# A change to a kernel

A Trainium2 kernel in Tile for eight cores. Each change is traced through the code before it is run; then its result is given, and at the end why.

## The inputs

From the reference program:

~~~python
kernel_name = 'mk_adaln_d1_jaxref_r8_f9248b'
_drawn_inputs = setup_float32
def setup_float32(seed: int=0):
    np.random.seed(seed)
    _w = jnp.asarray
    def _L0_attn_setup():
        import jax, jax.numpy as jnp
        import numpy as np
        D_MODEL, D_QKV, N_HEADS = (128, 64, 16)
        key = jax.random.key(0)
        k_x, k_qkv, k_out = jax.random.split(key, 3)
        X = jax.random.normal(k_x, (2, 256, D_MODEL), dtype=jnp.float32)
        W_qkv = jax.random.normal(k_qkv, (D_MODEL, 3 * D_QKV * N_HEADS), dtype=jnp.float32) * D_MODEL ** (-0.5)
        W_out = jax.random.normal(k_out, (D_QKV * N_HEADS, D_MODEL), dtype=jnp.float32) * (D_QKV * N_HEADS) ** (-0.5)
        return {'X': X, 'W_qkv': W_qkv, 'W_out': W_out}
    _L0_attn_in = _L0_attn_setup()
    def _L0_ffn_setup():
        import jax, jax.numpy as jnp
        import numpy as np
        E = 8
        TOP_K = 2
        DIM = 128
        HID = 256
        key = jax.random.key(0)
        k1, k2, k3, k4, k5 = jax.random.split(key, 5)
        s = 0.02
        x = jax.random.normal(k1, (2, 256, DIM), dtype=jnp.float32)
        Wg = jax.random.normal(k2, (DIM, E), dtype=jnp.float32) * s
        W1 = jax.random.normal(k3, (E, DIM, HID), dtype=jnp.float32) * s
        W2 = jax.random.normal(k4, (E, DIM, HID), dtype=jnp.float32) * s
        W3 = jax.random.normal(k5, (E, HID, DIM), dtype=jnp.float32) * s
        return {'x': x, 'Wg': Wg, 'W1': W1, 'W2': W2, 'W3': W3}
    _L0_ffn_in = _L0_ffn_setup()
    _L0_c = _w((lambda *s: np.random.randn(*s).astype(np.float32) * 0.05)(1, 128))
    _L0_wmod = _w((lambda *s: np.random.randn(*s).astype(np.float32) * 0.05)(128, 6 * 128) * 128 ** (-0.5))
    _d = {'L0_attn_X': _L0_attn_in['X'], 'L0_attn_W_qkv': _L0_attn_in['W_qkv'], 'L0_attn_W_out': _L0_attn_in['W_out'], 'L0_ffn_Wg': _L0_ffn_in['Wg'], 'L0_ffn_W1': _L0_ffn_in['W1'], 'L0_ffn_W2': _L0_ffn_in['W2'], 'L0_ffn_W3': _L0_ffn_in['W3'], 'L0_c': _L0_c, 'L0_wmod': _L0_wmod}
    _x0 = _d['L0_attn_X']
    _d['L0_attn_X'] = jax.random.normal(jax.random.fold_in(jax.random.key(0), 1), (1, 2048, 128), dtype=_x0.dtype)
    del _x0
    return _d
def setup_float32(seed=0):
    import zlib
    import numpy as np
    out = dict(_drawn_inputs(seed))
    spreads = {}
    factors = {'L0_ffn_Wg': 8.0, 'L0_ffn_W1': 8.0, 'L0_ffn_W2': 8.0, 'L0_ffn_W3': 8.0}
    for name, (base, spread) in spreads.items():
        noise = np.random.default_rng([zlib.crc32(name.encode()), seed]).standard_normal(out[name].shape)
        drawn = base * np.exp(spread * noise) if base else spread * noise
        out[name] = jnp.asarray(drawn.astype(out[name].dtype))
    for name, factor in factors.items():
        out[name] = (out[name] * factor).astype(out[name].dtype)
    return out
def setup_inputs():
    return {k: jnp.asarray(v).astype(jnp.bfloat16) for k, v in setup_float32(0).items()}
~~~

## The kernel

This version passes the check below. Lines that stand in the diff are not repeated here, as marked.

~~~python
import math
from concourse import mybir, bass
from concourse.kernels.custom_comms.mesh import tile_mesh_allgather_device, tile_mesh_alltoall_device
F32 = mybir.dt.float32
BF16 = mybir.dt.bfloat16
U32 = mybir.dt.uint32
AF = mybir.ActivationFunctionType
ALU = mybir.AluOpType
ET = mybir.EngineType
GROUPS = [list(range(8))]
# ... lines 11 to 16 stand in the diff
    return {"L0_attn_W_qkv": (None, ("core_a", "core_b", "hbm"))}
def kernel(tc, ins, outs):
    nc = tc.nc
    x, wqkv, wout = ins["L0_attn_X"], ins["L0_attn_W_qkv"], ins["L0_attn_W_out"]
    wg, w1, w2, w3 = ins["L0_ffn_Wg"], ins["L0_ffn_W1"], ins["L0_ffn_W2"], ins["L0_ffn_W3"]
    c, wmod = ins["L0_c"], ins["L0_wmod"]
    out = outs[0]
    xv = x[:].rearrange("b (p t) d -> p (b t) d", t=16)
    xh = x[:].rearrange("b (h p t) d -> (b h) p t d", h=2, t=16)
# ... lines 26 to 33 stand in the diff
        manual.__enter__()
        x_sb = cst.tile([128, 6, 128], BF16, name="x_sb")
        w_sb = cst.tile([128, 384], BF16, name="w_sb")
        c_col = cst.tile([128, 1], BF16, name="c_col")
        wm_sb = cst.tile([128, 768], BF16, name="wm_sb")
        wo_sb = cst.tile([128, 8, 128], BF16, name="wo_sb")
        wg_sb = cst.tile([128, 8], BF16, name="wg_sb")
        w1_sb = cst.tile([128, 8, 256], BF16, name="w1_sb")
        w2_sb = cst.tile([128, 8, 256], BF16, name="w2_sb")
        w3_sb = cst.tile([128, 16, 128], BF16, name="w3_sb")
        xo_sb = cst.tile([T, NB, 128], BF16, name="xo_sb")
        nc.scalar.dma_start(out=c_col[:], in_=c[:].rearrange("a p -> p a"))
        nc.sync.dma_start(out=x_sb[:, 0:4, :], in_=xv[:, 0:4, :])
        pid = nc.sync.partition_id()
        nc.sync.dma_start(out=x_sb[:, 4:6, :], in_=xv[:, bass.ds(pid * 2, 2), :])
        nc.scalar.dma_start(out=w_sb[:], in_=wqkv[:, :])
        nc.sync.dma_start(out=wm_sb[:], in_=wmod[:, :])
        def late_loads(after):
            first = nc.sync.dma_start(out=wo_sb[:], in_=wout[:, :].rearrange("(r p) d -> p r d", p=128))
            tc.add_manual_dep(first.ins, after.ins.name, mybir.DependencyInfo(mybir.DependencyClass.Sync, mybir.DependencyReason.DATA),
                              reason="the exchange of the normalised tokens goes first")
            nc.sync.dma_start(out=w3_sb[:], in_=w3[:].rearrange("e (b p) d -> p (e b) d", p=128))
            nc.sync.dma_start(out=wg_sb[:], in_=wg[:, :])
            nc.sync.dma_start(out=w1_sb[:], in_=w1[:].rearrange("e d h -> d e h"))
            nc.sync.dma_start(out=w2_sb[:], in_=w2[:].rearrange("e d h -> d e h"))
            half, ti = pid // 4, pid % 4
            for b in range(NB):
                nc.sync.dma_start(out=xo_sb[:, b:b + 1, :],
                                  in_=xh[bass.ds(half, 1), :, bass.ds(ti + 4 * b, 1), :].rearrange("h p t d -> (h p) t d"))
        ident_f = cst.tile([128, 128], F32, name="ident_f")
        ident = cst.tile([128, 128], BF16, name="ident")
        epsc = cst.tile([128, 1], F32, name="epsc")
        mhalf = cst.tile([128, 4], F32, name="mhalf")
        iota8 = cst.tile([128, 8], F32, name="iota8")
        v_aug = cst.tile([128, 16, 2, 65], BF16, name="v_aug")
        nc.gpsimd.memset(epsc[:], 1e-5)
        for idt in (ident, ident_f):
            nc.gpsimd.memset(idt[:], 0.0)
            nc.gpsimd.affine_select(out=idt[:], in_=idt[:], compare_op=ALU.not_equal, fill=1.0,
                                    base=0, pattern=[[-1, 128]], channel_multiplier=1)
        nc.gpsimd.memset(mhalf[:], -0.5)
        nc.gpsimd.memset(v_aug[:, :, :, 64:65], 1.0)
        for e in range(8):
            nc.gpsimd.memset(iota8[:, e:e + 1], float(e))
        ones = cst.tile([T, 128], BF16, name="ones")
        nc.gpsimd.memset(ones[:], 1.0)
        onef = cst.tile([128, 1], F32, name="onef")
        nc.gpsimd.memset(onef[:], 1.0)
        warm = cst.tile([128, 128], BF16, name="warm")
        nc.vector.memset(warm[:], 0.0)
        qT = cst.tile([128, 2048], BF16, name="qT")
        kT = cst.tile([128, 2048], BF16, name="kT")
        hT0 = cst.tile([128, 512], BF16, name="hT0")
        hTo = cst.tile([128, 256], BF16, name="hTo")
        hTg = cst.tile([128, 8, 256], BF16, name="hTg")
        hn = cst.tile([128, 6, 128], BF16, name="hn")
        st = cst.tile([128, 6, 6], F32, name="st")
        mv = cst.tile([128, 6, 2], F32, name="mv")
        rs = cst.tile([128, 6], F32, name="rs")
        ec = cst.tile([128, 1], F32, name="ec")
        sc = cst.tile([128, 1], BF16, name="sc")
        modc = cst.tile([128, 6], F32, name="modc")
        opc = cst.tile([128, 6], F32, name="opc")
        wq = cst.tile([128, 3, 128], BF16, name="wq")
        nmr = cst.tile([128, 1], F32, name="nmr")
        nc.gpsimd.tensor_copy(out=wq[:], in_=w_sb[:].rearrange("p (m t) -> p t m", t=3))
        def stats(t):
            nc.vector.bn_stats(out=st[:, t, :], in_=x_sb[:, t, :])
        def aggr(t):
            nc.vector.bn_aggr(out=mv[:, t, :], in_=st[:, t, :])
        def normalize(t, eng):
            eng.tensor_scalar(out=hn[:, t, :], in0=x_sb[:, t, :], scalar1=mv[:, t, 0:1], scalar2=rs[:, t:t + 1],
                              op0=ALU.subtract, op1=ALU.mult)
        def transposes(dst, ts, warm_after=0):
            ps_t = psm.tile([128, 512], BF16, name="ps_t", tag="m")
            for i, t in enumerate(ts):
                nc.tensor.transpose(out=ps_t[:, i * 128:(i + 1) * 128], in_=hn[:, t, :], identity=ident[:])
                keep_warm(warm_after)
            return lambda: nc.vector.tensor_scalar(out=dst, in0=ps_t[:, 0:128 * len(ts)], scalar1=opc[:, 1:2], scalar2=modc[:, 0:1],
                                                   op0=ALU.mult, op1=ALU.add)
        def hT(g):
            return hT0[:] if g == 0 else hTg[:, 2 * g:2 * g + 2, :].rearrange("p r t -> p (r t)")
        def proj(t, g, pool=psm, tag="m"):
            ps = pool.tile([128, 512], F32, name="ps_p", tag=tag)
            nc.tensor.matmul(out=ps[:], lhsT=wq[:, t, :], rhs=hT(g), start=True, stop=True)
            return ps
        def proj_v(g):
            ps_v = psm.tile([128, 4, 128], F32, name="ps_v", tag="m")
# ... lines 122 to 131 stand in the diff
            return last
        nc.scalar.preload_act_table_set("natural_log_exp_and_others")
        nc.scalar.activation(out=ec[:], in_=c_col[:], func=AF.Exp, scale=-1.0)
        keep_warm(WARM[0])
        for t in range(4):
            stats(t)
            if t:
                aggr(t - 1)
        aggr(3)
        nc.scalar.activation(out=rs[:, 0:4], in_=mv[:, 0:4, 1], func=AF.Ln, bias=epsc[:])
        nc.scalar.activation(out=rs[:, 0:4], in_=rs[:, 0:4], func=AF.Exp, scale=-0.5)
        nc.vector.tensor_scalar(out=ec[:], in0=ec[:], scalar1=1.0, scalar2=None, op0=ALU.add)
        stats(4)
        nc.vector.reciprocal(out=ec[:], in_=ec[:])
        stats(5)
        nc.vector.tensor_tensor(out=sc[:], in0=ec[:], in1=c_col[:], op=ALU.mult)
        aggr(4)
        aggr(5)
        nc.gpsimd.tensor_scalar(out=rs[:, 4:6], in0=mv[:, 4:6, 1], scalar1=1e-5, scalar2=None, op0=ALU.add)
        nc.gpsimd.tensor_tensor(out=rs[:, 4:6], in0=rs[:, 4:6], in1=mhalf[:, 0:2], op=ALU.pow)
        ps_mod = psm.tile([128, 512], F32, name="ps_mod", tag="m")
        for j in (1, 0, 2, 3, 4, 5):
            nc.tensor.matmul(out=ps_mod[:, j:j + 1], lhsT=wm_sb[:, j * 128:(j + 1) * 128], rhs=sc[:], start=True, stop=True)
        nc.vector.scalar_tensor_tensor(out=nmr[:], in0=mv[:, 3, 0:1], scalar=-1.0, in1=rs[:, 3:4], op0=ALU.mult, op1=ALU.mult)
        normalize(0, nc.vector)
        normalize(1, nc.vector)
        nc.scalar.activation(out=hn[:, 3, :], in_=x_sb[:, 3, :], func=AF.Identity, scale=rs[:, 3:4], bias=nmr[:])
        nc.scalar.preload_act_table_set("exp_and_others")
        nc.vector.tensor_scalar(out=opc[:], in0=ps_mod[:, 0:6], scalar1=1.0, scalar2=None, op0=ALU.add)
        nc.vector.tensor_copy(out=modc[:], in_=ps_mod[:, 0:6])
        normalize(2, nc.vector)
        evac_a = transposes(hT0[:, 0:256], (0, 1), WARM[1])
        evac_a()
# ... lines 165 to 224 stand in the diff
        def ln2(qb):
            recv = recvs[qb]
            ps_o = psm.tile([128, 512], F32, name="ps_wo", tag="m")
            for r in range(8):
                nc.tensor.matmul(out=ps_o[0:T, 0:128], lhsT=recv[:, r, :], rhs=wo[:, r, :], start=(r == 0), stop=(r == 7))
            x2 = wrk.tile([T, 128], F32, name="x2", tag="x2")
            nc.vector.tensor_tensor(out=x2[:], in0=ps_o[0:T, 0:128], in1=xo_sb[:, qb, :], op=ALU.add)
            st2 = wrk.tile([T, 6], F32, name="st2", tag="st2")
            mv2 = wrk.tile([T, 2], F32, name="mv2", tag="mv2")
            rs2 = wrk.tile([T, 2], F32, name="rs2", tag="rs2")
            nc.vector.bn_stats(out=st2[:], in_=x2[:])
            nc.vector.bn_aggr(out=mv2[:], in_=st2[:])
            nc.vector.tensor_scalar(out=rs2[:, 0:1], in0=mv2[:, 1:2], scalar1=1e-5, scalar2=None, op0=ALU.add)
            nc.gpsimd.tensor_tensor(out=rs2[:, 1:2], in0=rs2[:, 0:1], in1=mhalf[0:T, 0:1], op=ALU.pow)
            h2 = wrk.tile([T, 128], F32, name="h2", tag="h2")
            nc.vector.tensor_scalar(out=h2[:], in0=x2[:], scalar1=mv2[:, 0:1], scalar2=rs2[:, 1:2], op0=ALU.subtract, op1=ALU.mult)
            return x2, h2
        def ffn_mm(ps, w, q, h2b):
            for e in range(4):
                for j in range(2):
                    nc.tensor.matmul(out=ps[:, e, j, :], lhsT=w[:, 4 * q + e, j * 128:(j + 1) * 128], rhs=h2b[:], start=True, stop=True)
        def top2(h2f, half):
            ps_l = psm.tile([128, 512], F32, name="ps_l", tag="m")
            nc.tensor.matmul(out=ps_l[0:T, 0:8], lhsT=h2f[:], rhs=wgf[:], start=True, stop=True)
            mx = wrk.tile([T, 8], F32, name="mx", tag="mx")
            ix = wrk.tile([T, 8], U32, name="ix", tag="ix")
            dd = wrk.tile([T, 2], F32, name="dd", tag="dd")
            oh = wrk.tile([T, 4, 8], F32, name="oh", tag="oh")
            lg = ps_l[0:T, 0:8]
            nc.vector.max(out=mx[:], in_=lg)
            nc.vector.tensor_tensor(out=dd[:, 0:1], in0=mx[:, 0:1], in1=mx[:, 1:2], op=ALU.subtract)
            nc.vector.max_index(out=ix[:], in_max=mx[:], in_values=lg)
            for j in range(2):
                nc.vector.tensor_scalar(out=oh[:, j, :], in0=iota8[0:T, :], scalar1=ix[:, j:j + 1], scalar2=half, op0=ALU.is_equal, op1=ALU.mult)
            nc.vector.tensor_tensor(out=oh[:, 2, :], in0=oh[:, 0, :], in1=oh[:, 1, :], op=ALU.subtract)
            nc.vector.tensor_tensor(out=oh[:, 3, :], in0=oh[:, 0, :], in1=oh[:, 1, :], op=ALU.add)
            return oh, dd
        def combine(oh, dd, fill=None):
            cw = wrk.tile([T, 8], BF16, name="cw", tag="cw")
            dg = wrk.tile([T, T, 8], BF16, name="dg", tag="dg")
            nc.vector.scalar_tensor_tensor(out=cw[:], in0=oh[:, 2, :], scalar=dd[:, 1:2], in1=oh[:, 3, :], op0=ALU.mult, op1=ALU.add)
            nc.vector.tensor_tensor(out=dg[:], in0=id8[:], in1=cw[:].unsqueeze(1).to_broadcast([T, T, 8]), op=ALU.mult)
            return dg
        def spread(dg):
            ps_c = psm.tile([128, T, 8], F32, name="ps_c", tag="m")
            nc.tensor.matmul(out=ps_c[:].rearrange("p t e -> p (t e)"), lhsT=ones[:], rhs=dg[:].rearrange("p t e -> p (t e)"), start=True, stop=True)
            return ps_c
        def weigh(acts, ps_c, q):
            nc.vector.tensor_tensor(out=acts[:, 4 * q:4 * q + 4], in0=acts[:, 4 * q:4 * q + 4],
                                    in1=ps_c[:, :, 4 * q:4 * q + 4].rearrange("p t e -> p e t").unsqueeze(2).to_broadcast([128, 4, 2, T]), op=ALU.mult)
        def h2_tiles():
            return (wrk.tile([128, T], F32, name="h2f", tag="h2f"), wrk.tile([128, T], BF16, name="h2b", tag="h2b"),
                    wrk.tile([128, 8, 2, T], BF16, name="acts", tag="acts"))
        def post(qb, out, sfx=""):
            x2, h2 = ln2(qb)
            yield
            h2f, h2b, acts = h2_tiles()
            ps_h = psm.tile([128, 512], F32, name="ps_h", tag="m")
            nc.tensor.transpose(out=ps_h[:, 0:T], in_=h2[:], identity=ident_f[0:T, 0:T])
            nc.vector.tensor_scalar(out=h2f[:], in0=ps_h[:, 0:T], scalar1=opc[:, 4:5], scalar2=modc[:, 3:4], op0=ALU.mult, op1=ALU.add)
            nc.vector.tensor_copy(out=h2b[:], in_=h2f[:])
            yield
            oh, dd = top2(h2f, 0.25)
            for q in range(2):
                ph = psm.tile([128, 4, 2, T], F32, name="ps_hh", tag="m")
                ffn_mm(ph, w1_sb, q, h2b)
                yield
                pg = psm.tile([128, 4, 2, T], F32, name="ps_gg", tag="m")
                ffn_mm(pg, w2_sb, q, h2b)
                yield
                th = wrk.tile([128, 4, 2, T], BF16, name="th", tag="th")
                hm = wrk.tile([128, 4, 2, T], BF16, name="hm", tag="hm")
                nc.scalar.activation(out=th[:], in_=ph[:], func=AF.Tanh, scale=0.5)
                if q == 0:
                    nc.scalar.activation(out=dd[:, 1:2], in_=dd[:, 0:1], func=AF.Tanh, scale=0.5)
                nc.vector.scalar_tensor_tensor(out=hm[:], in0=th[:], scalar=1.0, in1=ph[:], op0=ALU.add, op1=ALU.mult)
                nc.vector.tensor_tensor(out=acts[:, 4 * q:4 * q + 4], in0=pg[:], in1=hm[:], op=ALU.mult)
                if q == 0:
                    dg = combine(oh, dd)
                yield
            ps_c = spread(dg)
            for q in range(2):
                weigh(acts, ps_c, q)
            yield
            ps_y = psm.tile([128, 512], F32, name="ps_y", tag="m")
            for k in range(16):
                nc.tensor.matmul(out=ps_y[:, 0:T], lhsT=w3g[:, k, :], rhs=acts[:, k // 2, k % 2, :], start=(k == 0), stop=(k == 15))
            yT = wrk.tile([128, T], F32, name="yT", tag="yT")
            nc.vector.tensor_copy(out=yT[:], in_=ps_y[:, 0:T])
            yield
            ps_z = psm.tile([128, 512], F32, name="ps_z", tag="m")
            nc.tensor.transpose(out=ps_z[0:T, 0:128], in_=yT[:], identity=ident_f[:])
            res = wrk.tile([T, 128], BF16, name="res", tag="res")
            nc.vector.tensor_tensor(out=res[:], in0=ps_z[0:T, 0:128], in1=x2[:], op=ALU.add)
            out(qb, res, sfx)
        def post_tail(qb, flag_sum, flag_test):
            keep_warm(TAIL_WARM[0])
            x2, h2 = ln2(qb)
            keep_warm(TAIL_WARM[1])
            h2f, h2b, acts = h2_tiles()
            ps_h = psm.tile([128, 512], F32, name="ps_h", tag="m")
            nc.tensor.transpose(out=ps_h[:, 0:T], in_=h2[:], identity=ident_f[0:T, 0:T])
            ps_h2 = psm.tile([128, 512], F32, name="ps_h2", tag="m")
            nc.tensor.transpose(out=ps_h2[:, 0:T], in_=h2[:], identity=ident_f[0:T, 0:T])
# ... lines 329 to 337 stand in the diff
            cwb = wrk.tile([128, 8, T], BF16, name="cwb", tag="cwb")
            nc.scalar.activation(out=dd[:, 1:2], in_=dd[:, 0:1], func=AF.Tanh, scale=0.5)
            ffn_mm(h0, w1_sb, 0, h2b)
            nc.scalar.activation(out=hh[:, 0:4], in_=h0[:], func=AF.Silu)
            ffn_mm(h1, w1_sb, 1, h2b)
# ... lines 343 to 356 stand in the diff
            flag_test(ps_f)
            ps_y = psm.tile([128, 512], F32, name="ps_y", tag="m")
            for k in range(16):
                nc.tensor.matmul(out=ps_y[0:T, 0:128], lhsT=acts[:, k // 2, k % 2, :], rhs=w3g[:, k, :], start=(k == 0), stop=(k == 15))
            res = wrk.tile([T, 128], BF16, name="res", tag="res")
            nc.vector.tensor_tensor(out=res[:], in0=ps_y[0:T, 0:128], in1=x2[:], op=ALU.add)
            return res
        def store(qb):
            nc.sync.dma_start(out=outv[:, 4 * qb:4 * qb + 4, :].rearrange("(h p) t d -> p h (t d)", h=2),
                              in_=fins[qb][:].rearrange("p (h t) d -> p h (t d)", h=2))
        emit_s(0)
        emit_s(1)
        proj_v(0)
        gab = cst.tile([128, 2, 128], F32, name="gab")
        wo = cst.tile([128, 8, 128], BF16, name="wo")
        w3g = cst.tile([128, 16, 128], BF16, name="w3g")
        wgf = cst.tile([128, 8], F32, name="wgf")
        id8 = cst.tile([T, T, 8], BF16, name="id8")
        def q_rest(g):
            ps = proj(0, g)
            nc.vector.tensor_copy(out=qT[:, 512 * g:512 * g + 512], in_=ps[:])
        def gates():
            scb = cst.tile([128, 128], BF16, name="scb")
            gsg = cst.tile([128, 2, 128], F32, name="gsg")
            glo = cst.tile([128, 2, 128], F32, name="glo")
            nc.vector.tensor_copy(out=scb[:], in_=sc[:].to_broadcast([128, 128]))
            ps_g = psm.tile([128, 2, 128], F32, name="ps_g", tag="m")
            nc.tensor.matmul(out=ps_g[:, 0, :], lhsT=scb[:], rhs=wm_sb[:, 256:384], start=True, stop=True)
            nc.tensor.matmul(out=ps_g[:, 1, :], lhsT=scb[:], rhs=wm_sb[:, 640:768], start=True, stop=True)
            nc.vector.tensor_copy(out=gsg[:], in_=ps_g[:])
            nc.vector.tensor_scalar(out=gab[:], in0=gsg[:], scalar1=0.25, scalar2=None, op0=ALU.max)
            nc.vector.scalar_tensor_tensor(out=gab[:], in0=gsg[:], scalar=0.0, in1=gab[:], op0=ALU.is_ge, op1=ALU.mult)
            nc.vector.tensor_scalar(out=glo[:], in0=gsg[:], scalar1=-0.25, scalar2=None, op0=ALU.min)
            nc.vector.scalar_tensor_tensor(out=glo[:], in0=gsg[:], scalar=0.0, in1=glo[:], op0=ALU.is_lt, op1=ALU.mult)
            nc.vector.tensor_tensor(out=gab[:], in0=gab[:], in1=glo[:], op=ALU.add)
            nc.gpsimd.tensor_tensor(out=wo[:], in0=wo_sb[:], in1=gab[:, 0:1, :].to_broadcast([128, 8, 128]), op=ALU.mult)
            nc.gpsimd.tensor_tensor(out=w3g[:], in0=w3_sb[:], in1=gab[:, 1:2, :].to_broadcast([128, 16, 128]), op=ALU.mult)
            nc.gpsimd.tensor_copy(out=id8[:], in_=ident[0:T, 0:T].unsqueeze(2).to_broadcast([T, T, 8]))
            nc.vector.tensor_copy(out=wgf[:], in_=wg_sb[:])
        def project(g):
            k = k_evac(proj(1, g), g, (0, 128, 512))
            if g == 1:
# ... lines 399 to 416 stand in the diff
            held.append(res)
        def step(b):
# ... lines 419 to 448 stand in the diff
        cnts = cst.tile([128, 8, 1], F32, name="cnts")
        rdf = rd[:].rearrange("p b h i -> p (b h i)")
        nc.vector.tensor_scalar(out=oks[:, 0, :], in0=rdf, scalar1=RD_LO, scalar2=None, op0=ALU.is_ge)
        nc.vector.scalar_tensor_tensor(out=oks[:, 1, :], in0=rdf, scalar=RD_HI, in1=oks[:, 0, :], op0=ALU.is_le, op1=ALU.mult)
# ... lines 453 to 459 stand in the diff
            cc.wait_inc(ag, n1, acquire=[fins[last - 1][:]])
            cc.wait_inc(agc, n2, acquire=[cnts[:]])
        store(last - 1)
        tot = cst.tile([1, 1], F32, name="tot")
        bad = cst.tile([1, 1], mybir.dt.int32, name="bad")
        def flag_sum():
            ps_f = psm.tile([128, 512], F32, name="ps_f", tag="m")
            nc.tensor.matmul(out=ps_f[0:1, 0:8], lhsT=onef[:], rhs=cnts[:].rearrange("p r f -> p (r f)"), start=True, stop=True)
            return ps_f
        def flag_test(ps_f):
            nc.vector.tensor_reduce(out=tot[:], in_=ps_f[0:1, 0:8], axis=mybir.AxisListType.X, op=ALU.add)
# ... lines 471 to 478 stand in the diff
            for qb in range(NB):
                att = wrk.tile([128, 4, 2, 64], BF16, name="att_m", tag="att")
# ... lines 481 to 487 stand in the diff
                        pt = wrk.tile([128, 16, 128], BF16, name="pt", tag="pt")
                        for j in range(4):
# ... lines 490 to 512 stand in the diff
~~~

## The check

Each version is built for the chip and then run in the instruction-level simulator with its race detector on. The run must end, and the outputs must be finite and agree with the reference within bounds. A version can fail by a data race, a semaphore race, a deadlock, NaN or inf, wrong values, a read of memory that it has not written, or a refusal by the build. The simulator fills memory that was never written with NaN and refuses most reads of bytes that still belong to an earlier tile. Tile gives a tile its slot at its first write; tiles of one tag take their slots in the order in which the code first writes them, while other ready work may be reordered; a deadlock over slots is found when the kernel is built.

## Change 1, to the kernel above

~~~diff
--- before.py
+++ after.py
@@ -11,6 +11,8 @@
 NB = 4
 RD_LO, RD_HI = math.exp(-60.0), math.exp(40.0)
 T = 64
+SUBS = 8
+SIZES = [3, 2] * 25 + [2, 1]
 WARM = (36, 2, 3, 6)
 TAIL_WARM = (22, 24, 14, 12)
 def input_shard_spec():
@@ -26,8 +28,9 @@
     outv = out[:].rearrange("b (p t) d -> p (b t) d", t=16)
     with tc.sbuf_pool(name="cst", bufs=1) as cst, \
          tc.sbuf_pool(name="wrk", bufs=2) as wrk, \
-         tc.sbuf_pool(name="pp", bufs=4) as pp, \
-         tc.psum_pool(name="pss", bufs=2) as pss, \
+         tc.sbuf_pool(name="pp", bufs=9) as pp, \
+         tc.psum_pool(name="psa", bufs=1) as psa, \
+         tc.psum_pool(name="psb", bufs=1) as psb, \
          tc.psum_pool(name="pso", bufs=1) as pso, \
          tc.psum_pool(name="psm", bufs=2) as psm:
         manual = tc.manual_schedule(engines={ET.PE, ET.Activation, ET.DVE, ET.SP})
@@ -122,10 +125,10 @@
             for i in range(4):
                 nc.tensor.matmul(out=ps_v[:, i, :], lhsT=hT(g)[:, i * 128:(i + 1) * 128], rhs=wq[:, 2, :], start=True, stop=True)
             nc.vector.tensor_copy(out=v_aug[:, 4 * g:4 * g + 4, :, 0:64], in_=ps_v[:].rearrange("p i (h d) -> p i h d", h=2))
-        ps_w = pss.tile([128, 2, 512], F32, name="ps_w", tag="s")
-        def keep_warm(n):
+        ps_w = psa.tile([128, 3, 512], F32, name="ps_w", tag="sa")
+        def keep_warm(n, dst=None):
             for _ in range(n):
-                nc.tensor.matmul(out=ps_w[:, 0, 0:128], lhsT=warm[:], rhs=warm[:], start=True, stop=True)
+                nc.tensor.matmul(out=ps_w[:, 0, 0:128] if dst is None else dst, lhsT=warm[:], rhs=warm[:], start=True, stop=True)
         def k_evac(ps, g, cuts=(0, 512)):
             for lo, hi in zip(cuts, cuts[1:]):
                 last = nc.vector.tensor_copy(out=kT[:, 512 * g + lo:512 * g + hi], in_=ps[:, lo:hi])
@@ -165,60 +168,87 @@
         evac_b = transposes(hT0[:, 256:512], (2, 3), WARM[1])
         evac_b()
         keep_warm(WARM[2])
-        ps_q = proj(0, 0, pso, "o0")
-        ps_k = proj(1, 0, pso, "o1")
+        ps_q = proj(0, 0, pso, "o")
+        ps_k = proj(1, 0)
         normalize(4, nc.vector)
         normalize(5, nc.vector)
         evac_o = transposes(hTo[:], (4, 5))
         keep_warm(WARM[3])
-        nc.scalar.activation(out=qT[:, 0:512], in_=ps_q[:], func=AF.Copy)
-        k_evac(ps_k, 0, (0, 128))
+        nc.scalar.activation(out=qT[:, 0:256], in_=ps_q[:, 0:256], func=AF.Copy)
+        nc.scalar.activation(out=qT[:, 256:512], in_=ps_q[:, 256:512], func=AF.Copy)
+        k_evac(ps_k, 0, (0, 384))
         evac_o()
         tile_mesh_allgather_device(tc, hTg[:], hTo[:], "R p f -> S p R f", replica_groups=GROUPS)
-        k_evac(ps_k, 0, (128, 512))
+        k_evac(ps_k, 0, (384, 512))
+        order = [(sb, kt) for lo, hi in ((0, 4), (4, 8), (8, 16)) for sb in (0, 1) for kt in range(lo, hi)]
+        order += [(sb, kt) for sb in range(2, SUBS) for kt in range(16)]
+        units, k = [], 0
+        for n in SIZES:
+            units.append(order[k:k + n])
+            k += n
+        COLS = {(0, 0): 0, (0, 1): 512, (1, 0): 256, (1, 1): 768, (2, 0): 1024, (2, 1): 1280}
+        SEQ = {1: ((0, 0), (0, 1)), 2: ((0, 0), (0, 1), (1, 0), (1, 1)),
+               3: ((0, 0), (0, 1), (2, 0), (1, 1), (1, 0), (2, 1))}
+        s_t, p_t, where = {}, {}, {}
+        def emit_s(u):
+            n = len(units[u])
+            s = psa.tile([128, 3 * 512], F32, name="s", tag="sa") if u % 2 == 0 else psb.tile([128, 2 * 512], F32, name="s", tag="sb")
+            s_t[u] = s
+            for i, h in SEQ[n]:
+                sb, kt = units[u][i]
+                o = COLS[i, h]
+                nc.tensor.matmul(out=s[:, o:o + 256], lhsT=kT[64 * h:64 * h + 64, kt * 128:(kt + 1) * 128],
+                                 rhs=qT[64 * h:64 * h + 64, sb * 256:sb * 256 + 256], start=True, stop=True)
+        def emit_exp(u):
+            n = len(units[u])
+            s = s_t.pop(u)
+            p = pp.tile([128, 3 * 512], BF16, name="p", tag="p")
+            for i, it in enumerate(units[u]):
+                where[it] = (p, i)
+            if n == 1:
+                dst, src = (t[:, 0:1024].rearrange("p (b c) -> p b c", b=2)[:, :, 0:256] for t in (p, s))
+            else:
+                dst, src = p[:, 0:512 * n], s[:, 0:512 * n]
+            nc.scalar.activation(out=dst, in_=src, func=AF.Exp, scale=0.125)
         po = {}
-        s_t = {}
-        p_t = {}
-        def emit_s(u):
-            qb, kt = divmod(u, 16)
-            s = pss.tile([128, 2, 512], F32, name="s", tag="s")
-            s_t[u] = s
-            for h in range(2):
-                nc.tensor.matmul(out=s[:, h, :], lhsT=kT[64 * h:64 * h + 64, kt * 128:(kt + 1) * 128],
-                                 rhs=qT[64 * h:64 * h + 64, qb * 512:qb * 512 + 512], start=True, stop=True)
-        def emit_exp(u):
-            p = pp.tile([128, 2, 512], BF16, name="p", tag="p")
-            p_t[u] = p
-            nc.scalar.activation(out=p[:], in_=s_t.pop(u)[:], func=AF.Exp, scale=0.125)
-        def emit_pv(u):
-            qb, kt = divmod(u, 16)
-            if kt == 0:
-                po[qb] = [pso.tile([128, 4, 65], F32, name=f"po{h}", tag=f"o{h}") for h in range(2)]
-            p = p_t.pop(u)
-            for h in range(2):
-                for i in range(4):
-                    nc.tensor.matmul(out=po[qb][h][:, i, :], lhsT=p[:, h, i * 128:(i + 1) * 128], rhs=v_aug[:, kt, h, :],
-                                     start=(kt == 0 and i == 0), stop=(kt == 15), skip_group_check=True)
-        rd = cst.tile([128, NB, 2, 4], F32, name="rd")
-        def norm_block(qb):
-            att = wrk.tile([128, 4, 2, 64], BF16, name="att", tag="att")
-            for h in range(2):
-                nc.vector.reciprocal(out=rd[:, qb, h, :], in_=po[qb][h][:, :, 64])
-            for h in range(2):
-                nc.vector.tensor_tensor(out=att[:, :, h, :], in0=po[qb][h][:, :, 0:64],
-                                        in1=rd[:, qb, h, :].unsqueeze(2).to_broadcast([128, 4, 64]), op=ALU.mult)
-            return att
+        rd = cst.tile([128, SUBS, 2, 2], F32, name="rd")
+        queue = [(sb, kt) for sb in range(SUBS) for kt in range(16)]
+        def emit_pv():
+            for _ in range(5):
+                if not queue or queue[0] not in where:
+                    return None
+                sb, kt = queue.pop(0)
+                p, n = where.pop((sb, kt))
+                if kt == 0:
+                    po[sb] = pso.tile([128, 2, 2, 65], F32, name="po", tag="o")
+                for h in range(2):
+                    for i in range(2):
+                        o = COLS[n, h] + 128 * i
+                        nc.tensor.matmul(out=po[sb][:, h, i, :], lhsT=p[:, o:o + 128], rhs=v_aug[:, kt, h, :],
+                                         start=(kt == 0 and h == 0 and i == 0), stop=(kt == 15), skip_group_check=True)
+                if kt == 15:
+                    return sb
+            return None
+        atts, attTs = {}, {}
+        def norm_sub(sb):
+            b, c = divmod(sb, 2)
+            if c == 0:
+                atts[b] = wrk.tile([128, 4, 2, 64], BF16, name="att", tag="att")
+            nc.vector.reciprocal(out=rd[:, sb], in_=po[sb][:, :, :, 64])
+            nc.vector.tensor_tensor(out=atts[b][:, 2 * c:2 * c + 2].rearrange("p i h d -> p h i d"), in0=po[sb][:, :, :, 0:64],
+                                    in1=rd[:, sb].unsqueeze(3).to_broadcast([128, 2, 2, 64]), op=ALU.mult)
         recvs, fins = {}, {}
-        def send_block(qb, att, sfx=""):
-            ps_t = psm.tile([128, 512], BF16, name="ps_at", tag="m")
-            for i in range(4):
-                nc.tensor.transpose(out=ps_t[:, i * 128:(i + 1) * 128], in_=att[:, i, :, :].rearrange("p h d -> p (h d)"), identity=ident[:])
-            attT = cst.tile([128, 8, T], BF16, name=f"attT{qb}{sfx}")
-            nc.vector.tensor_copy(out=attT[:].rearrange("p (h i) t -> p i h t", h=2), in_=ps_t[:].rearrange("p (i h t) -> p i h t", i=4, h=2))
-            recvs[qb] = cst.tile([128, 8, T], BF16, name=f"recv{qb}{sfx}")
-            return attT
-        def exchange(qb, attT):
-            tile_mesh_alltoall_device(tc, recvs[qb][:], attT[:], replica_groups=GROUPS)
+        def send_half(qb, c, att, sfx=""):
+            if c == 0:
+                attTs[qb] = cst.tile([128, 8, T], BF16, name=f"attT{qb}{sfx}")
+                recvs[qb] = cst.tile([128, 8, T], BF16, name=f"recv{qb}{sfx}")
+            ps_t = psm.tile([128, 256], BF16, name="ps_at", tag="m")
+            for i in range(2):
+                nc.tensor.transpose(out=ps_t[:, i * 128:(i + 1) * 128], in_=att[:, 2 * c + i, :, :].rearrange("p h d -> p (h d)"), identity=ident[:])
+            nc.vector.tensor_copy(out=attTs[qb][:].rearrange("p (h i) t -> p i h t", h=2)[:, 2 * c:2 * c + 2],
+                                  in_=ps_t[:].rearrange("p (i h t) -> p i h t", i=2, h=2))
+        def exchange(qb):
+            tile_mesh_alltoall_device(tc, recvs[qb][:], attTs[qb][:], replica_groups=GROUPS)
         def gather(qb, res, sfx=""):
             fins[qb] = cst.tile([T, 8, 128], BF16, name=f"fin{qb}{sfx}")
             tile_mesh_allgather_device(tc, fins[qb][:], res[:], "R p f -> S p R f", replica_groups=GROUPS)
@@ -329,9 +359,10 @@
             nc.vector.tensor_scalar(out=h2f[:], in0=ps_h[:, 0:T], scalar1=opc[:, 4:5], scalar2=modc[:, 3:4], op0=ALU.mult, op1=ALU.add)
             nc.scalar.activation(out=h2b[:], in_=ps_h2[:, 0:T], func=AF.Identity, scale=opc[:, 4:5], bias=modc[:, 3:4])
             oh, dd = top2(h2f, 0.5)
-            h0 = pso.tile([128, 4, 2, T], F32, name="h0", tag="o0")
-            g0 = pso.tile([128, 4, 2, T], F32, name="g0", tag="o1")
-            s_h1 = pss.tile([128, 2, 512], F32, name="s_h1", tag="s")
+            h0 = pso.tile([128, 4, 2, T], F32, name="h0", tag="o")
+            s_g0 = psb.tile([128, 2, 512], F32, name="s_g0", tag="sb")
+            g0 = s_g0[:, 0, :].rearrange("p (e j t) -> p e j t", e=4, j=2)
+            s_h1 = psa.tile([128, 3, 512], F32, name="s_h1", tag="sa")
             h1 = s_h1[:, 0, :].rearrange("p (e j t) -> p e j t", e=4, j=2)
             g1 = psm.tile([128, 4, 2, T], F32, name="g1", tag="m")
             hh = wrk.tile([128, 8, 2, T], BF16, name="hh", tag="hh")
@@ -343,14 +374,14 @@
             nc.scalar.activation(out=hh[:, 4:8], in_=h1, func=AF.Silu)
             ffn_mm(g0, w2_sb, 0, h2b)
             ffn_mm(g1, w2_sb, 1, h2b)
-            keep_warm(TAIL_WARM[2])
+            keep_warm(TAIL_WARM[2], h0[:, 0:1].rearrange("p e j t -> p (e j t)"))
             dg = combine(oh, dd)
             ps_c = spread(dg)
             nc.scalar.activation(out=cwb[:].rearrange("p e t -> p t e"), in_=ps_c[:], func=AF.Copy)
             ps_f = flag_sum()
-            keep_warm(TAIL_WARM[3])
-            for q, g in ((0, g0), (1, g1)):
-                nc.vector.tensor_tensor(out=acts[:, 4 * q:4 * q + 4], in0=g[:], in1=hh[:, 4 * q:4 * q + 4], op=ALU.mult)
+            keep_warm(TAIL_WARM[3], h0[:, 0:1].rearrange("p e j t -> p (e j t)"))
+            for q, g in ((0, g0), (1, g1[:])):
+                nc.vector.tensor_tensor(out=acts[:, 4 * q:4 * q + 4], in0=g, in1=hh[:, 4 * q:4 * q + 4], op=ALU.mult)
             for q in range(2):
                 nc.vector.tensor_tensor(out=acts[:, 4 * q:4 * q + 4], in0=acts[:, 4 * q:4 * q + 4],
                                         in1=cwb[:, 4 * q:4 * q + 4].unsqueeze(2).to_broadcast([128, 4, 2, T]), op=ALU.mult)
@@ -399,18 +430,18 @@
                 late_loads(k)
         from collections import defaultdict
         todo = defaultdict(list)
-        pre = {0: lambda: project(1)}
-        todo[1].append(lambda: proj_v(1))
-        todo[3].append(lambda: project(2))
-        todo[5].append(lambda: proj_v(2))
-        todo[6].append(lambda: project(3))
-        todo[8].append(lambda: proj_v(3))
-        todo[10].append(lambda: q_rest(1))
-        todo[11].append(gates)
-        todo[13].append(lambda: q_rest(2))
-        todo[20].append(lambda: q_rest(3))
-        N = 16 * NB
-        atts = {}
+        PRE, POST = 0, 1
+        todo[0, POST].append(lambda: project(1))
+        todo[1, POST].append(lambda: proj_v(1))
+        todo[3, POST].append(lambda: project(2))
+        todo[4, POST].append(lambda: proj_v(2))
+        todo[5, POST].append(lambda: project(3))
+        todo[6, POST].append(lambda: proj_v(3))
+        todo[8, POST].append(lambda: q_rest(1))
+        todo[9, POST].append(gates)
+        todo[11, POST].append(lambda: q_rest(2))
+        todo[16, POST].append(lambda: q_rest(3))
+        N = len(SIZES)
         posts = {}
         held = []
         def hold(qb, res, sfx):
@@ -419,30 +450,41 @@
             if b not in posts:
                 posts[b] = post(b, gather if b < NB - 2 else hold)
             next(posts[b], None)
-        for b in range(NB - 1):
-            base = 16 * (b + 1)
-            todo[base].append(lambda b=b: exchange(b, send_block(b, atts[b])))
-            for off in (3, 6, 7, 8, 9, 10, 11, 12, 13, 15):
-                todo[base + off].append(lambda b=b: step(b))
-            if b < NB - 2:
-                todo[base + 17].append(lambda b=b: step(b))
-                todo[base + 20].append(lambda b=b: store(b))
+        STEPS = ((4, PRE), (6, PRE), (6, POST), (7, PRE), (7, POST), (8, POST), (9, PRE), (9, POST), (10, POST), (12, PRE), (13, PRE))
+        def ended(u, sb):
+            norm_sub(sb)
+            b, c = divmod(sb, 2)
+            if sb == SUBS - 1:
+                return
+            todo[u + 1, POST].append(lambda: send_half(b, c, atts[b]))
+            if c == 1:
+                todo[u + 1, POST].append(lambda: exchange(b))
+                for off, slot in STEPS:
+                    todo[u + off, slot].append(lambda: step(b))
+                if b < NB - 2:
+                    todo[u + 16, POST].append(lambda: store(b))
         for u in range(N):
             emit_exp(u)
             if u + 2 < N:
                 emit_s(u + 2)
-            if u in pre:
-                pre[u]()
-            emit_pv(u)
-            if u % 16 == 15:
-                atts[u // 16] = norm_block(u // 16)
-            for f in todo[u]:
+            for f in todo.pop((u, PRE), ()):
                 f()
+            while True:
+                sb = emit_pv()
+                if sb is not None:
+                    ended(u, sb)
+                if u < N - 1 or not queue:
+                    break
+            for f in todo.pop((u, POST), ()):
+                f()
+        left = sorted(todo)
+        assert len(left) <= 1, left
         nc.scalar.preload_act_table_set("silu_and_others")
         last = NB - 1
-        ps_w = pss.tile([128, 2, 512], F32, name="ps_w2", tag="s")
-        attT = send_block(last, atts[last])
-        next(posts[last - 1], None)
+        ps_w = psa.tile([128, 3, 512], F32, name="ps_w2", tag="sa")
+        send_half(last, 1, atts[last])
+        for f in left:
+            next(posts[last - 1], None)
         fins[last - 1] = cst.tile([T, 8, 128], BF16, name="fin_p")
         oks = cst.tile([128, 2, 32], F32, name="oks")
         cnt = cst.tile([128, 1], F32, name="cnt")
@@ -453,7 +495,7 @@
         nc.vector.tensor_reduce(out=cnt[:], in_=oks[:, 1, :], axis=mybir.AxisListType.X, op=ALU.add)
         with tc.collective(replica_groups=GROUPS, shared_outs=[recvs[last][:], fins[last - 1][:], cnts[:]], sems=3) as cc:
             a2a, ag, agc = cc.sems
-            n0 = cc.remote_dma_broadcast_einops(recvs[last][:], attT[:], remote_sem=a2a, rearrange="R P S F -> S P R F")
+            n0 = cc.remote_dma_broadcast_einops(recvs[last][:], attTs[last][:], remote_sem=a2a, rearrange="R P S F -> S P R F")
             n1 = cc.remote_dma_broadcast_einops(fins[last - 1][:], held[0][:], remote_sem=ag, repeat="R p f -> S p R f")
             n2 = cc.remote_dma_broadcast_einops(cnts[:], cnt[:], remote_sem=agc, repeat="R p f -> S p R f")
             cc.wait_inc(a2a, n0, acquire=[recvs[last][:]])
@@ -471,8 +513,7 @@
             nc.vector.tensor_scalar(out=bad[:], in0=tot[:], scalar1=8 * 128 * 32 - 0.5, scalar2=None, op0=ALU.is_lt)
         res = post_tail(last, flag_sum, flag_test)
         gather(last, res)
-        for hf, eng in enumerate((nc.sync, nc.scalar)):
-            eng.dma_start(out=outv[64 * hf:64 * hf + 64, 4 * last:4 * last + 4, :], in_=fins[last][:, 4 * hf:4 * hf + 4, :])
+        store(last)
         manual.__exit__(None, None, None)
         unsafe = nc.values_load(bad[0:1, 0:1], min_val=0, max_val=1)
         with tc.If(unsafe > 0, preferred_fallthrough_block=False):
@@ -481,7 +522,8 @@
                 for i in range(4):
                     for h in range(2):
                         q0 = 512 * qb + 128 * i
-                        ss = [pss.tile([128, 2, 512], F32, name="s_m", tag="s") for _ in range(2)]
+                        ss = [psa.tile([128, 3, 512], F32, name="s_m", tag="sa")[:, 0:2, :],
+                              psb.tile([128, 2, 512], F32, name="s_n", tag="sb")[:, :, :]]
                         mm = wrk.tile([128, 2], F32, name="mm", tag="mm")
                         nm = wrk.tile([128, 1], F32, name="nm", tag="nm")
                         pm = wrk.tile([128, 16, 128], BF16, name="pm", tag="pm")
@@ -490,23 +532,25 @@
                             nc.tensor.matmul(out=ss[j // 2][:, j % 2, :], lhsT=qT[64 * h:64 * h + 64, q0:q0 + 128],
                                              rhs=kT[64 * h:64 * h + 64, 512 * j:512 * j + 512], start=True, stop=True)
                         for j in range(2):
-                            nc.vector.reduce_max(out=mm[:, j:j + 1], in_=ss[j][:].rearrange("p a b -> p (a b)"), axis=mybir.AxisListType.X)
+                            nc.vector.reduce_max(out=mm[:, j:j + 1], in_=ss[j].rearrange("p a b -> p (a b)"), axis=mybir.AxisListType.X)
                         nc.vector.tensor_tensor(out=nm[:], in0=mm[:, 0:1], in1=mm[:, 1:2], op=ALU.max)
                         nc.vector.tensor_scalar(out=nm[:], in0=nm[:], scalar1=-0.125, scalar2=None, op0=ALU.mult)
                         for j in range(2):
-                            nc.scalar.activation(out=pm[:, 8 * j:8 * j + 8, :], in_=ss[j][:].rearrange("p a (c k) -> p (a c) k", k=128),
+                            nc.scalar.activation(out=pm[:, 8 * j:8 * j + 8, :], in_=ss[j].rearrange("p a (c k) -> p (a c) k", k=128),
                                                  func=AF.Exp, scale=0.125, bias=nm[:])
                         for j in range(4):
                             ps_t = psm.tile([128, 4, 128], BF16, name="ps_pt", tag="m")
                             for k in range(4):
                                 nc.tensor.transpose(out=ps_t[:, k, :], in_=pm[:, 4 * j + k, :], identity=ident[:])
                             nc.vector.tensor_copy(out=pt[:, 4 * j:4 * j + 4, :], in_=ps_t[:])
-                        pv = pso.tile([128, 512], F32, name="pv", tag="o0")
+                        pv = pso.tile([128, 512], F32, name="pv", tag="o")
                         for k in range(16):
                             nc.tensor.matmul(out=pv[:, 0:65], lhsT=pt[:, k, :], rhs=v_aug[:, k, h, :], start=(k == 0), stop=(k == 15))
-                        nc.vector.reciprocal(out=rd[:, qb, h, i:i + 1], in_=pv[:, 64:65])
-                        nc.vector.tensor_scalar(out=att[:, i, h, :], in0=pv[:, 0:64], scalar1=rd[:, qb, h, i:i + 1], scalar2=None, op0=ALU.mult)
-                exchange(qb, send_block(qb, att, "m"))
+                        nc.vector.reciprocal(out=rd[:, 2 * qb + i // 2, h, i % 2:i % 2 + 1], in_=pv[:, 64:65])
+                        nc.vector.tensor_scalar(out=att[:, i, h, :], in0=pv[:, 0:64], scalar1=rd[:, 2 * qb + i // 2, h, i % 2:i % 2 + 1], scalar2=None, op0=ALU.mult)
+                for ch in range(2):
+                    send_half(qb, ch, att, "m")
+                exchange(qb)
                 for _ in post(qb, gather, "m"):
                     pass
                 store(qb)
~~~

### Trace

1. The hunks in order.
 - Constants: `SUBS = 8` and `SIZES`, 52 entries.
 - Pools: `pp` goes from 4 to 9 buffers. `pss` (2 × 2 banks) becomes `psa` and `psb`.
 - `ps_w` moves to tag `sa`; `keep_warm` gains `dst`.
 - `ps_q` goes to `pso` tag `o`, `ps_k` to `psm`. The K copy is cut at 384.
 - Scores, exp, PV and normalisation use 256-query sub-blocks and units of 1 to 3 items. `send_block` becomes `send_half`.
 - Tail: `h0` in `o`, `g0` in `sb`, `h1` in `sa`; warm-up writes go into `h0`.
 - Schedule: `todo` is keyed by (unit, slot), with `ended`, `STEPS` and `left`.
 - The last store uses `store(last)`; the fallback uses the new pools and `rd` layout.

2. Counts. 25·5 + 2 + 1 = 128 = 8·16, so the units cover `order` exactly and N = 52. Even units go to `psa` and odd ones to `psb`; every 3 sits at an even u, u=50 has 2 items and u=51 has 1. PSUM is 3+2+1+2 = 8 banks, exactly the memory. In SBUF, `pp` grows from 4·2048 = 8192 to 9·3072 = 27648 B. The large printed tiles leave tens of KiB below the roughly 208 KiB usable, so space is not close.

3. Score columns. Do two row tiles write one bank together? Heads 0 and 1 use partitions 0–63 and 64–127. With n=2, head 0 fills bank 0 and head 1 bank 1. With n=3, `COLS` puts (2,0) and (2,1) both in bank 2, and the Trainium skill's PSUM page warns of a collision between different row tiles there. `SEQ[3]` is (0,0),(0,1),(2,0),(1,1),(1,0),(2,1). Between the two bank-2 writes stands (1,0), which uses the same row tile as (2,0) and so streams behind it; (2,1) starts after (1,0), as the TensorE page gives MATMUL starts in program order. The neighbours that can overlap name different banks. Each product is one `start=True` matmul; a later one in the bank clears bits, not data. `SEQ` closes this.

4. Exp. For n=3, columns 0:1536 are all written; for n=2, 0:1024. For n=1, only 0:256 and 512:768 are written, and the rearranged `dst` and `src` touch only those. PV reads `COLS[n, h] + 128*i`, inside the same ranges. No unwritten byte is read.

5. Inputs of the scores. `order` has kt 0–3 at indices 0–7, kt 4–7 at 8–15, kt 8–15 at 16–31. u0 needs K columns 0:384 and u1 needs kt 3, covered by the second `k_evac`. u3 (index 8) is emitted at u=1, after `project(1)` at (0,POST). u6 holds index 16, emitted at u=4 after `project(2)` at 3. u8 holds index 20 (kt 12), emitted at u=6 after `project(3)` at 5. u12 holds index 32 (sb 2), emitted at u=10 after `q_rest(1)` at 8. sb 4 and sb 6 come at indices 64 and 96, long after 11 and 16. All sources precede their readers.

6. V. PV of kt 4 first occurs at u=3 (`proj_v(1)` at 1), kt 8 at u=6 (`proj_v(2)` at 4), kt 12 at u=8 (`proj_v(3)` at 6). Closed.

7. Can the nine `p` slots deadlock? sb 1 waits while sb 0 finishes. p0 is free after u0, p3 after u3, p7 after u7, p8 after u8. Held at exp(10): p1, p2, p4, p5, p6, p9, plus p10, which makes seven. At u=9, (0,15) ends sb 0; u=10 runs (1,0)–(1,4) and frees p1, p2, p4; u=11 runs kt 5–9 and frees p5, p6, p9. Were slots strictly rotated, p10 would need p1's slot, freed by PV at u=10, behind `emit_s(12)`, which waits for exp(10): a cycle. Slots, however, are taken from a free pool, so p10 takes one freed earlier. Seven of nine closes it under that rule; this is the thinnest margin in the change.

8. Score slots. `emit_s(u+2)` waits for exp(u), emitted before it; exp(u) waits for scores emitted two units earlier. No cycle. `ps_w` is last written by `keep_warm(WARM[3])`, before `emit_s(0)`.

9. `po`, one bank. Four groups share it; `start` is set only at kt=0, h=0, i=0, so the rest find clear bits and overwrite, then add. The PSUM page names this idiom safe for disjoint columns. po[1] starts at u=10, after `norm_sub(0)` at u=9. `rd[:, sb]` is [128,2,2], as is `po[..., 64]`; the multiply has one PSUM input and three free dimensions. Output order p h i d matches.

10. Sub-block ends: sb 0–7 at u = 9, 13, 18, 25, 31, 38, 44, 51. `post` needs 11 resumptions; `STEPS` has 11. For b=0 they run at 17 to 26, b=1 at 29 to 38, b=2 at 42 to 51. The last is (51,PRE), which runs, so `held[0]` exists and `left` is empty. Stores fall at 29 and 41, after the gathers at 26 and 38. `gates` at 9 precedes use at 17. The closures bind `b` and `c` per call of `ended`.

11. `psm` with two slots: does `send_half` land while `ph` and `pg` are both held? They are held from (7,PRE) to (7,POST) and (9,PRE) to (9,POST), where only PV stands between. `send_half(1,0)` runs at (19,POST) behind step 3, with only `ph` held. `send_half(2,0)` at (32,POST) and `send_half(3,0)` at (45,POST) follow the consuming step in their lists, since that step was appended earlier. Closed. At the start, `ps_k` holds one slot while transposes (4,5) use the other, freed by `evac_b`; no DVE wait points backwards.

12. Halves. `attTs[qb]` is made at c=0 and viewed p i h t; slices 0:2 and 2:4 are both written before `exchange`. For block 3 the second half is sent after the loop, before the remote broadcast. `ps_t` holds aligned even bf16 runs.

13. Tail. `ps_w2` is last written by `keep_warm(TAIL_WARM[1])`, before `s_h1` takes the single `sa` slot; later warm-ups write `h0[:, 0:1]`, 128 columns. They follow the Silu read of `h0`, a tracked dependency, and `h0` is not read again in printed lines. `g0` is one bank of `sb`, free after exp(51). `g1[:]` and `g0` are both access patterns, as `in0=g` needs.

14. `rd` still flattens to 32 values for `oks`. `store(last)` maps rows 64·h+p to `fins[:, 4h:4h+4]`, as the two removed DMAs did. In the fallback, `2*qb + i // 2, h, i % 2` names the same statistic, and each pool gives one score tile per trip, freed by its exp.

15. Forecast. No operand is illegal and no read precedes its writer. The riskiest access is exp(10)'s first write of its `p` tile; free-pool allocation, with seven of nine slots live, closes it. Next is bank 2 of a three-item unit, closed by `SEQ`. The version should pass.

Verdict before the run: it passes the check (chance of passing: 80 in 100).

### Result

The version failed with a data race.

~~~text
concourse.bass_interp.WorkerRaceCondition: Worker process crashed during simulation: 1 (exit code 1), 2 (exit code 1), 3 (exit code 1), 4 (exit code 1), 5 (exit code 1), 6 (exit code 1), 7 (exit code 1), 8 (exit code 1)
Worker 1 raised bass_rust.PsumBankConflict: PSUM bank conflict (core 0): PE WRITE(s_301) and the earlier PE WRITE(s_301) both use PSUM bank 2, partitions 0-31, and nothing orders them: the earlier instruction is PE instruction #140 and engine PE is only synchronized with PE instructions through #134. PSUM collision: two Tensor Engine matmuls from different row tiles (stationary operands at SBUF partitions 0 and 64, tiling mode 64x128) write the same PSUM bank quadrant (partitions 0-127 and 0-127) without ordering. The PE array runs different row tiles of one tiling mode concurrently; on trn2 t [cut]
Prior Instruction I-304 :  PE Matmult out=[dt.float32@s_301_set+1024:[[1536, 128], [1, 256]]] in=[dt.bfloat16@qT_165_set:[[2048, 64], [1, 256]], dt.bfloat16@kT_166_set+256:[[2048, 64], [1, 128]]] start_tensor_calc=True stop_tensor_calc=True tile_size=(64, 128) tile_position=(0, 0) ldweights=False  layer=timed_kernel
Current Instruction I-307 :  PE Matmult out=[dt.float32@s_301_set+1280:[[1536, 128], [1, 256]]] in=[dt.bfloat16@qT_165_set+131072:[[2048, 64], [1, 256]], dt.bfloat16@kT_166_set+131328:[[2048, 64], [1, 128]]] start_tensor_calc=True stop_tensor_calc=True tile_size=(64, 128) tile_position=(64, 0) ldweights=False  update:S[PE_88]+=6 layer=timed_kernel
Prior Instruction Traceback:
File "kernel.py", line 398, in kernel
emit_s(0)
File "kernel.py", line 200, in emit_s
nc.tensor.matmul(out=s[:, o:o + 256], lhsT=kT[64 * h:64 * h + 64, kt * 128:(kt + 1) * 128],
~~~

## Why change 1 failed

Another version passed the same check. Against the failing version (the hunks that bear on the fault; 2 others are left out):

~~~diff
--- before.py
+++ after.py
@@ -84,7 +84,9 @@
         nc.gpsimd.memset(onef[:], 1.0)
         warm = cst.tile([128, 128], BF16, name="warm")
         nc.vector.memset(warm[:], 0.0)
-        qT = cst.tile([128, 2048], BF16, name="qT")
+        qz = cst.tile([128, 2, 2048], BF16, name="qz")
+        nc.vector.memset(qz[64:128, 0, :], 0.0)
+        nc.vector.memset(qz[0:64, 1, :], 0.0)
         kT = cst.tile([128, 2048], BF16, name="kT")
         hT0 = cst.tile([128, 512], BF16, name="hT0")
         hTo = cst.tile([128, 256], BF16, name="hTo")
@@ -174,42 +176,37 @@
         normalize(5, nc.vector)
         evac_o = transposes(hTo[:], (4, 5))
         keep_warm(WARM[3])
-        nc.scalar.activation(out=qT[:, 0:256], in_=ps_q[:, 0:256], func=AF.Copy)
-        nc.scalar.activation(out=qT[:, 256:512], in_=ps_q[:, 256:512], func=AF.Copy)
+        for h in range(2):
+            nc.scalar.activation(out=qz[64 * h:64 * h + 64, h, 0:256], in_=ps_q[64 * h:64 * h + 64, 0:256], func=AF.Copy)
         k_evac(ps_k, 0, (0, 384))
         evac_o()
         tile_mesh_allgather_device(tc, hTg[:], hTo[:], "R p f -> S p R f", replica_groups=GROUPS)
         k_evac(ps_k, 0, (384, 512))
+        for h in range(2):
+            nc.vector.tensor_copy(out=qz[64 * h:64 * h + 64, h, 256:512], in_=ps_q[64 * h:64 * h + 64, 256:512])
         order = [(sb, kt) for lo, hi in ((0, 4), (4, 8), (8, 16)) for sb in (0, 1) for kt in range(lo, hi)]
         order += [(sb, kt) for sb in range(2, SUBS) for kt in range(16)]
         units, k = [], 0
         for n in SIZES:
             units.append(order[k:k + n])
             k += n
-        COLS = {(0, 0): 0, (0, 1): 512, (1, 0): 256, (1, 1): 768, (2, 0): 1024, (2, 1): 1280}
-        SEQ = {1: ((0, 0), (0, 1)), 2: ((0, 0), (0, 1), (1, 0), (1, 1)),
-               3: ((0, 0), (0, 1), (2, 0), (1, 1), (1, 0), (2, 1))}
         s_t, p_t, where = {}, {}, {}
         def emit_s(u):
             n = len(units[u])
             s = psa.tile([128, 3 * 512], F32, name="s", tag="sa") if u % 2 == 0 else psb.tile([128, 2 * 512], F32, name="s", tag="sb")
             s_t[u] = s
-            for i, h in SEQ[n]:
-                sb, kt = units[u][i]
-                o = COLS[i, h]
-                nc.tensor.matmul(out=s[:, o:o + 256], lhsT=kT[64 * h:64 * h + 64, kt * 128:(kt + 1) * 128],
-                                 rhs=qT[64 * h:64 * h + 64, sb * 256:sb * 256 + 256], start=True, stop=True)
+            for i, (sb, kt) in enumerate(units[u]):
+                for h in range(2):
+                    o = 512 * i + 256 * h
+                    nc.tensor.matmul(out=s[:, o:o + 256], lhsT=kT[:, kt * 128:(kt + 1) * 128],
+                                     rhs=qz[:, h, sb * 256:sb * 256 + 256], start=True, stop=True)
         def emit_exp(u):
             n = len(units[u])
             s = s_t.pop(u)
             p = pp.tile([128, 3 * 512], BF16, name="p", tag="p")
             for i, it in enumerate(units[u]):
                 where[it] = (p, i)
-            if n == 1:
-                dst, src = (t[:, 0:1024].rearrange("p (b c) -> p b c", b=2)[:, :, 0:256] for t in (p, s))
-            else:
-                dst, src = p[:, 0:512 * n], s[:, 0:512 * n]
-            nc.scalar.activation(out=dst, in_=src, func=AF.Exp, scale=0.125)
+            nc.scalar.activation(out=p[:, 0:512 * n], in_=s[:, 0:512 * n], func=AF.Exp, scale=0.125)
         po = {}
         rd = cst.tile([128, SUBS, 2, 2], F32, name="rd")
         queue = [(sb, kt) for sb in range(SUBS) for kt in range(16)]
@@ -405,7 +402,8 @@
         id8 = cst.tile([T, T, 8], BF16, name="id8")
         def q_rest(g):
             ps = proj(0, g)
-            nc.vector.tensor_copy(out=qT[:, 512 * g:512 * g + 512], in_=ps[:])
+            for h in range(2):
+                nc.vector.tensor_copy(out=qz[64 * h:64 * h + 64, h, 512 * g:512 * g + 512], in_=ps[64 * h:64 * h + 64, :])
         def gates():
             scb = cst.tile([128, 128], BF16, name="scb")
             gsg = cst.tile([128, 2, 128], F32, name="gsg")
~~~

A three-item unit places `(2, 0): 1024` and `(2, 1): 1280` in one bank: 1280 + 256 = 1536, and bank 2 holds fp32 columns 1024 to 1535. Head 0 reads `kT` and `qT` from partition 0, head 1 from partition 64, so the two products are different row tiles.

`emit_s(0)` issues `SEQ[3]`. I-304 is (2,0) (`kT` offset 256, kt 2, output +1024) and I-307 is (2,1) (output +1280). No semaphore lies between them: PE is synchronized only through #134, and I-304 is #140. Columns 0 to 1023 keep head 0 in bank 0 and head 1 in bank 1. The original kernel's `s[:, h, :]` gave each head its own bank.

The rule stands in the Trainium skill's PSUM page and in the message: software must order different row tiles of one tiling mode that write one bank and quadrant.

The repair cures it. `qz` is zeroed outside each head's 64 partitions and filled per head, and the matmul contracts all 128 rows of `kT`. There is one row tile left, and the zero rows add nothing.

On a chip, overlapping writes of this kind raise error 1004 at four or more columns. Whether they overlap here, with (1,0) of the first tile in between, is not run and no page settles it.

The trace in hindsight. Step 3 went wrong. It found the pair and the hazard, then closed it with "(2,1) starts after (1,0), as the TensorE page gives MATMUL starts in program order" and "`SEQ` closes this". It assumed that start order plus one intervening matmul counts as ordering. The same TensorE page shows row tiles running concurrently about 4 ns apart, so start order alone does not keep the writes of different row tiles apart. The PSUM page's warning asks for synchronization, and no increment or wait between the two can be seen in `emit_s`. `COLS` and `SEQ[3]` alone showed the pair in the first unit.

Step 15 repeated the error by ranking bank 2 as closed and below the `p` slots. Recounting step 2's totals, the seven live `p` slots in step 7 and the sub-block ends in step 10 gives the same numbers. The trace predicted no fault at all.

To carry over. When a repacking puts two matmuls of one tiling mode with operands at different start partitions into one PSUM bank and quadrant, look for a wait or an explicit drain between them; issue order, or a same-tile matmul in between, is not the synchronization that the PSUM page asks for.
